# A change to a kernel

A Trainium2 kernel in raw Bass. Each change is traced through the code before it is run; then its result is given, and at the end why.

## The inputs

From the reference program:

~~~python
kernel_name = 'mk_adaln_d1_jaxref_r8_3658cc'
_drawn_inputs = setup_inputs
def setup_inputs(seed: int=0):
    np.random.seed(seed)
    _w = jnp.asarray
    def _L0_attn_setup():
        import jax, jax.numpy as jnp
        import numpy as np
        N_HEAD = 16
        EPS = 1e-06
        def _linear_attention(q, k, v):
            B, H, D = (q.shape[1], q.shape[2], q.shape[3])
            def step(carry, qkv_t):
                S, z = carry
                qt, kt, vt = qkv_t
                S = S + kt[..., :, None] * vt[..., None, :]
                z = z + kt
                num = jnp.einsum('bhi,bhij->bhj', qt, S)
                den = jnp.sum(qt * z, axis=-1, keepdims=True)
                return ((S, z), num / (den + EPS))
            S0 = jnp.zeros((B, H, D, D), q.dtype)
            z0 = jnp.zeros((B, H, D), q.dtype)
            _, y = jax.lax.scan(step, (S0, z0), (q, k, v))
            return y
        key = jax.random.key(seed)
        k1, k2, k3 = jax.random.split(key, 3)
        B, T, C = (2, 256, 128)
        x = jax.random.normal(k1, (B, T, C), dtype=jnp.float32)
        w_attn = jax.random.normal(k2, (C, 3 * C), dtype=jnp.float32) * 0.02
        w_proj = jax.random.normal(k3, (C, C), dtype=jnp.float32) * 0.02
        return {'x': x, 'w_attn': w_attn, 'w_proj': w_proj}
    _L0_attn_in = _L0_attn_setup()
    def _L0_ffn_setup():
        import jax, jax.numpy as jnp
        import numpy as np
        D = 128
        H = 512
        E = 8
        B, N = (2, 256)
        key = jax.random.key(seed)
        ks = jax.random.split(key, 5)
        x = jax.random.normal(ks[0], (B, N, D), dtype=jnp.float32)
        W1 = jax.random.normal(ks[1], (E, D, H), dtype=jnp.float32) / np.sqrt(D)
        W2 = jax.random.normal(ks[2], (E, H, D), dtype=jnp.float32) / np.sqrt(H)
        Wg = jax.random.normal(ks[3], (D, E), dtype=jnp.float32) / np.sqrt(D)
        bg = jax.random.normal(ks[4], (E,), dtype=jnp.float32) * 0.01
        return {'x': x, 'W1': W1, 'W2': W2, 'Wg': Wg, 'bg': bg}
    _L0_ffn_in = _L0_ffn_setup()
    _L0_c = _w((lambda *s: np.random.randn(*s).astype(np.float32) * 0.05)(2, 128))
    _L0_wmod = _w((lambda *s: np.random.randn(*s).astype(np.float32) * 0.05)(128, 6 * 128) * 128 ** (-0.5))
    _d = {'L0_attn_x': _L0_attn_in['x'], 'L0_attn_w_attn': _L0_attn_in['w_attn'], 'L0_attn_w_proj': _L0_attn_in['w_proj'], 'L0_ffn_W1': _L0_ffn_in['W1'], 'L0_ffn_W2': _L0_ffn_in['W2'], 'L0_ffn_Wg': _L0_ffn_in['Wg'], 'L0_ffn_bg': _L0_ffn_in['bg'], 'L0_c': _L0_c, 'L0_wmod': _L0_wmod}
    _x0 = _d['L0_attn_x']
    _d['L0_attn_x'] = jax.random.normal(jax.random.fold_in(jax.random.key(seed), 1), (2, 2048, 128), dtype=_x0.dtype)
    del _x0
    return _d
def setup_inputs(seed=0):
    import zlib
    import numpy as np
    out = dict(_drawn_inputs(seed))
    spreads = {}
    factors = {'L0_attn_w_attn': 8.0, 'L0_attn_w_proj': 8.0, 'L0_ffn_bg': 3.051}
    for name, (base, spread) in spreads.items():
        noise = np.random.default_rng([zlib.crc32(name.encode()), seed]).standard_normal(out[name].shape)
        drawn = base * np.exp(spread * noise) if base else spread * noise
        out[name] = jnp.asarray(drawn.astype(out[name].dtype))
    for name, factor in factors.items():
        out[name] = (out[name] * factor).astype(out[name].dtype)
    return out
~~~

## The kernel

This version passes the check below. Parts that the changes do not touch are left out, as marked.

~~~python
from contextlib import ExitStack
import concourse.bass as bass
from concourse import mybir
F32 = mybir.dt.float32
I32 = mybir.dt.int32
ALU = mybir.AluOpType
ACT = mybir.ActivationFunctionType
AX = mybir.AxisListType
B, T, C = 2, 2048, 128
HEADS, HD = 16, 8
E, HID = 8, 512
P = 128
NT = B * T // P
GT = 4
HEAD, TAIL = slice(0, 2 * GT), slice(2 * GT, NT)
FIRST, LAST = (0, 1), (2, 3)
G = NT // GT
L = 64
# ... lines 19 to 23 left out
QUADS = 4
# ... lines 25 to 29 left out
EARLY = GT * (G - 2) - (E - 1)
# ... lines 31 to 35 left out
def wait_ge(eng, sem, value):
    if not isinstance(value, int) or value > 0:
        eng.wait_ge(sem, value)
class Count:
    def __init__(self, eng, sem, before=0):
        self.eng, self.sem, self.before, self.n = eng, sem, before, 0
# ... lines 42 to 47 left out
def build(nc, x, w_attn, w_proj, w1, w2, wg, bg, c, wmod, out):
    sorted_rows = nc.dram_tensor("sorted_rows", ((E * EXPERT_TILES + 1) * P, ROW), F32, kind="Internal").ap()
    with ExitStack() as ctx:
        def sb(name, shape, dt=F32):
            return ctx.enter_context(nc.sbuf_tensor(name, shape, dt))
# ... lines 53 to 66 left out
        c_exp = sb("c_exp", [P, B])
        c_silu = sb("c_silu", [P, B])
        c_bc = sb("c_bc", [P, B, P])
        sa_col = sb("sa_col", [P, B])
        ca1_col = sb("ca1_col", [P, B])
        mod_bc = sb("mod_bc", [P, B, 4, C])
        gate_a = sb("gate_a", [P, B, 2, C])
        gate_s = sb("gate_s", [P, B, 2, C])
        ident = sb("ident", [P, P])
        ones = sb("ones", [P, P])
        zeros = sb("zeros", [P, ROW])
        upper = sb("upper", [P, P])
        block = sb("block", [P, P])
        block_b = sb("block_b", [P, B, 4 * HD])
        quad_head = sb("quad_head", [P, QUADS])
        causal = sb("causal", [P, QUADS, L])
        iota_tok = sb("iota_tok", [1, E, NT])
        iota_tile = sb("iota_tile", [1, ROUNDS * RING, E])
        prefer = sb("prefer", [P, GT, E])
        stats = sb("stats", [P, NT, 6])
        mean = sb("mean", [P, NT])
        var = sb("var", [P, NT])
        diff = sb("diff", [P, NT])
        root = sb("root", [P, NT])
        rstd, shift = sb("rstd", [P, NT]), sb("shift", [P, NT])
        minus_half = sb("minus_half", [P, GT])
        stats2 = sb("stats2", [P, GT, 6])
        mean2, diff2, var2, guess2, newton2, rstd2 = (
            sb(n, [P, GT]) for n in ("mean2", "diff2", "var2", "guess2", "newton2", "rstd2"))
        xhat = sb("xhat", [P, GT, C])
# ... lines 97 to 102 left out
        k_t = [sb(f"k_t{n}", [P, GT * P]) for n in range(2)]
        k_q = [sb(f"k_q{n}", [P, QUADS, GT * P]) for n in range(2)]
        q_m = [sb(f"q_m{n}", [P, QUADS, GT * P]) for n in range(2)]
# ... lines 106 to 113 left out
        probs = sb("probs", [P, 2, B, QUADS, QUADS * L])
# ... lines 115 to 158 left out
        w1_cur = [k_q[0][:, n, :] for n in range(WBUFS)]
        w2_cur = [k_q[1][:, n, :].rearrange("p (k c) -> p k c", k=HC) for n in range(WBUFS)]
# ... lines 161 to 166 left out
        x_in = [sem(f"x_in{g}") for g in range(G)]
        c_in, wmod_in, wqkv_in, wproj_in, wgate_in, w1_in, w2_in = (
            sem(n) for n in ("c_in", "wmod_in", "wqkv_in", "wproj_in", "wgate_in", "w1_in", "w2_in"))
        consts, masks = sem("consts"), sem("masks")
        c_exp_done, c_ready, cols_mm, mod_mm, quad_ready, mod_out, gate_chain, gates_ready = (
            sem(n) for n in ("c_exp_done", "c_ready", "cols_mm", "mod_mm", "quad_ready", "mod_out", "gate_chain",
# ... lines 173 to 177 left out
        eq_ready, ek_ready, q_ready, k_ready, qm_ready = (
            sem(n) for n in ("eq_ready", "ek_ready", "q_ready", "k_ready", "qm_ready"))
        v_ready, kn_ready, kq_ready, qz_ready, inv_ready, inv_mm, rden_ready = (
            sem(n) for n in ("v_ready", "kn_ready", "kq_ready", "qz_ready", "inv_ready", "inv_mm", "rden_ready"))
# ... lines 182 to 184 left out
        var2_ready, guess2_ready, norm2_ready, centred, plain_ready = (
            sem(n) for n in ("var2_ready", "guess2_ready", "norm2_ready", "centred", "plain_ready"))
# ... lines 187 to 208 left out
        def _(sp):
# ... lines 210 to 212 left out
            for g in range(G):
# ... lines 214 to 217 left out
            def tile_of(n):
                return sp.value_load(t_row_i[0:1, n:n + 1] if isinstance(n, int) else t_row_i[0:1, bass.ds(n, 1)],
                                     min_val=0, max_val=E * EXPERT_TILES)
            def fetch(tile, row, there):
                sp.dma_start(row, sorted_v[bass.ds(tile, 1)].rearrange("o p c -> p (o c)")).then_inc(there, 16)
            def load(n, ring):
                tile = tile_of(n)
                if not isinstance(n, int) or n >= RING * OPEN:
# ... lines 226 to 228 left out
            sp.wait_ge(y_mm, 1 + 4 * (G - 1))
            sp.wait_ge(score_mm, 16 * (G - 1))
            for half in range(2):
                sp.wait_ge(scattered[half], 16 * (GT * (G // 2 - 1) + half))
            for n in range(RING):
                load(n, n)
            sp.wait_ge(y_mm, 1 + 4 * G)
# ... lines 236 to 245 left out
            with sp.Fori(OPEN, ROUNDS - 1) as k:
# ... lines 247 to 253 left out
        def _(pool):
# ... lines 255 to 263 left out
            bl = block[:].rearrange("p (h j) -> p h j", j=HD)
# ... lines 265 to 267 left out
            nc.gpsimd.affine_select(out=bl, in_=bl, compare_op=ALU.is_ge, fill=0.0, base=HD - 1,
                                    pattern=[[HD, HEADS], [0, HD]], channel_multiplier=-1).then_inc(masks, 1)
            chain.link(nc.gpsimd.memset(causal[:], 1.0))
            for half in range(2):
                rows = slice(L * half, L * half + L)
                nc.gpsimd.affine_select(out=causal[rows], in_=causal[rows], compare_op=ALU.is_ge, fill=0.0, base=0,
                                        pattern=[[0, QUADS], [1, L]], channel_multiplier=-1).then_inc(masks, 1)
                pool.wait_ge(masks, 2 + half)
            for n in range(2):
                nc.gpsimd.memset(v_m[n][:], 0.0).then_inc(masks, 1)
            for n in range(2):
                nc.gpsimd.memset(k_q[n][:], 0.0).then_inc(masks, 1)
            for n in range(2):
                nc.gpsimd.memset(k_n[n][:], 0.0).then_inc(masks, 1)
# ... lines 282 to 287 left out
            nc.gpsimd.iota(iota_tok[:], pattern=[[0, E], [P, NT]], base=0, channel_multiplier=0,
                           allow_small_or_imprecise_dtypes=True).then_inc(masks, 1)
            nc.gpsimd.iota(iota_tile[:], pattern=[[1, ROUNDS * RING], [0, E]], base=0, channel_multiplier=0,
                           allow_small_or_imprecise_dtypes=True).then_inc(masks, 1)
            nc.gpsimd.iota(prefer[:], pattern=[[0, GT], [-1, E]], base=E, channel_multiplier=0,
                           allow_small_or_imprecise_dtypes=True).then_inc(masks, 1)
            nc.gpsimd.iota(counts[:], pattern=[[REGION, E], [0, GT + 1]], base=0, channel_multiplier=0,
                           allow_small_or_imprecise_dtypes=True).then_inc(masks, 1)
            nc.gpsimd.iota(region[:], pattern=[[REGION, E]], base=0, channel_multiplier=0,
                           allow_small_or_imprecise_dtypes=True).then_inc(masks, 1)
# ... lines 298 to 302 left out
            nc.gpsimd.memset(carry[:, :, 0:1], 0.0).then_inc(masks, 1)
            gates = Count(pool, gate_chain)
            pool.wait_ge(var_ready, 2)
            nc.gpsimd.tensor_tensor(root[:, TAIL], var[:, TAIL], minus_half[:, 0:1].broadcast_to([P, NT - 2 * GT]), ALU.pow
                                    ).then_inc(root_ready, 1)
            pool.wait_ge(probs_ready, 2)
            for b in range(B):
                g_in = mod_bc[:, b, 0:4:3, :]
                gates.link(nc.gpsimd.tensor_scalar(gate_s[:, b], g_in, 0.0, None, ALU.is_ge))
                gates.link(nc.gpsimd.tensor_scalar(gate_s[:, b], gate_s[:, b], 2.0, -1.0, ALU.mult, ALU.add))
                gates.link(nc.gpsimd.tensor_tensor(gate_a[:, b], gate_s[:, b], g_in, ALU.mult))
                gates.link(nc.gpsimd.tensor_scalar(gate_a[:, b], gate_a[:, b], MOD_MIN, None, ALU.max))
                gates.link(nc.gpsimd.tensor_tensor(g_in, gate_a[:, b], gate_s[:, b], ALU.mult))
            pool.wait_ge(wproj_in, 16)
            for b in range(B):
                last = nc.gpsimd.tensor_tensor(wproj_b[:, b], wproj[:], mod_bc[:, b, 0], ALU.mult)
# ... lines 319 to 321 left out
            for n in range(2):
                nc.gpsimd.tensor_copy(row_buf[n][:, :, 2 * C:3 * C].rearrange("p (b s) c -> p b s c", b=B),
                                      mod_bc[:, :, 3, :].unsqueeze(2).broadcast_to([P, B, 2, C])
# ... lines 325 to 328 left out
            def route_norm(r, par):
                ready = r + 1 if isinstance(r, int) else pool.to_reg(r + 1)
                x1, h2 = row_buf[par][:, :, C:2 * C], row_buf[par][:, :, 0:C]
                pool.wait_ge(masks, 2)
                pool.wait_ge(norm2_ready, ready)
                nc.gpsimd.tensor_tensor(h2, x1, mean2[:].unsqueeze(2).broadcast_to([P, GT, C]), ALU.subtract
                                        ).then_inc(centred, 1)
                pool.wait_ge(masks, 2)
                pool.wait_ge(centred, ready)
                nc.gpsimd.tensor_tensor(h2, h2, rstd2[:].unsqueeze(2).broadcast_to([P, GT, C]), ALU.mult
                                        ).then_inc(plain_ready, 1)
            def route_scatter(r, par):
                there = r + 1 if isinstance(r, int) else pool.to_reg(r + 1)
                pool.wait_ge(gate_rows, 2)
                pool.wait_ge(slots_ready, there)
                for t in range(GT):
# ... lines 345 to 357 stand in the diff
            route_scatter(G - 2, 0)
            def rows_out(n, ring):
                ready = n + 1 if isinstance(n, int) else pool.to_reg(n + 1)
                pool.wait_ge(gate_rows, 2)
                pool.wait_ge(yrow_ready, ready)
                pool.indirect_dma_start(out_rows, bass.IndirectOffsetOnAxis(ap=slot_token[ring][:], axis=0),
                                        y_row[ring], None, bounds_check=B * T - 1, oob_is_err=False
                                        ).then_inc(row_out[ring], 16)
            for n in range(RING * OPEN):
                if n == SCATTER_AT:
                    route_scatter(G - 1, 1)
                rows_out(n, n % RING)
            with pool.Fori(OPEN, ROUNDS - 1) as k:
# ... lines 371 to 375 left out
        def _(act):
# ... lines 377 to 383 left out
            def front_norm(f):
                if not isinstance(f, int) or f:
                    if isinstance(f, int) and f == 2:
# ... lines 387 to 393 left out
            def front_ht(f):
                act.wait_ge(xt_mm, f + 1)
                for b in range(B):
                    cols = slice(2 * P * b, 2 * P * b + 2 * P)
# ... lines 398 to 400 left out
            def front_exp(f, chain):
# ... lines 402 to 407 left out
                act.wait_ge(k_ready, f)
                nc.scalar.activation(exp_k[:], relu_k[:], ACT.Exp, scale=-1.0).then_inc(ek_ready, 1)
            def masked_q(f, par):
                act.wait_ge(q_ready, f + 1)
                for a in range(QUADS):
                    last = nc.scalar.activation(q_m[par][:, a, :], q_t[par][:], ACT.Copy, scale=quad_head[:, a:a + 1])
                last.then_inc(qm_ready, 1)
            def front_v(f, par):
                act.wait_ge(v_mm, f + 1)
                nc.scalar.activation(v_n[par][:], F0[:].rearrange("p (n c) -> p n c", n=CHUNKS), ACT.Copy)
                for half in range(2):
                    rows = slice(L * half, L * half + L)
                    for a in range(2):
                        at = HD * (2 * half + a)
                        last = nc.scalar.activation(
                            v_m[par][rows, :, a, :].rearrange("p n (q r) -> p n q r", q=QUADS)[:, :, :, at:at + HD],
# ... lines 424 to 429 stand in the diff
                    last = nc.scalar.activation(k_q[par][rows, q, :], k_t[par][rows, :], ACT.Copy)
                last.then_inc(kq_ready, 1)
            def front_kn(f, par):
                act.wait_ge(kt_mm, f + 1)
                for half in range(2):
                    rows = slice(L * half, L * half + L)
                    last = nc.scalar.activation(
                        k_n[par][rows].rearrange("p n (q h r) -> p n q h r", q=QUADS, h=2)[:, :, :, half, :],
                        F1[rows].rearrange("p (n q r) -> p n q r", n=CHUNKS, q=QUADS), ACT.Copy)
                last.then_inc(kn_ready, 1)
            def front_rden(f, par):
                act.wait_ge(inv_mm, f + 1)
                nc.scalar.activation(rden[par][:], F2[:], ACT.Copy).then_inc(rden_ready, 1)
            def route_turned(r):
                act.wait_ge(h2t_mm, r + 1)
                nc.scalar.activation(h2_t[:], F0[:], ACT.Copy).then_inc(h2t_ready, 1)
            def step(g, par, chain, front=True, norm=True, route=True):
                f, fpar = g + 1, 1 - par
                if front:
# ... lines 449 to 461 stand in the diff
            act.wait_ge(norm_ready, 1)
            front_norm(0)
            front_ht(0)
            act.wait_ge(quad_ready, 1)
            front_exp(0, chain)
# ... lines 467 to 472 stand in the diff
            step(0, 0, chain, route=False)
            before = chain.n
            with act.Fori(0, G // 2 - 2) as k:
                step(2 * k + 1, 1, Count(act, act_chain, before + 4 * k))
                step(2 * k + 2, 0, Count(act, act_chain, before + 4 * k + 2))
            chain.n = before + 2 * (G - 4)
            step(G - 3, 1, chain)
            step(G - 2, 0, chain, norm=False)
            step(G - 1, 1, None, front=False, norm=False)
            nc.scalar.activation(gelu_warm[:], c_col[:, 0:1], ACT.Gelu_apprx_tanh)
            def pick_w1(n, wbuf, code, j):
# ... lines 484 to 495 left out
            def load_code(codes, k):
                return act.value_load(codes[0:1, k:k + 1] if isinstance(k, int) else codes[0:1, bass.ds(k, 1)],
                                      min_val=0, max_val=E ** RING - 1)
            act.wait_ge(w1_in, 16)
            act.wait_ge(score_mm, 16 * (G - 1))
# ... lines 501 to 506 left out
            for n in range(RING * OPEN):
                hidden(n, n % 2)
                if n == TURN_AT + 1:
                    route_turned(G - 1)
# ... lines 511 to 532 left out
            with act.Fori(OPEN, ROUNDS - 1) as k:
# ... lines 534 to 536 left out
        def _(dve):
            V = nc.vector
            chain = Count(dve, dve_chain)
            def spread(st, mean, diff, var, chain):
# ... lines 541 to 543 left out
                V.tensor_scalar(mean, mean, 0.5, None, ALU.mult)
                V.tensor_scalar(var, var, 1.0 / C, EPS, ALU.mult, ALU.add)
                chain.link(V.tensor_tensor(diff, diff, diff, ALU.mult))
                return V.scalar_tensor_tensor(out=var, in0=diff, scalar=0.25, in1=var, op0=ALU.mult, op1=ALU.add)
            def newton(rstd, guess, tmp, var, chain):
                chain.link(V.tensor_tensor(tmp, guess, guess, ALU.mult))
                chain.link(V.tensor_tensor(tmp, tmp, var, ALU.mult))
                chain.link(V.tensor_scalar(tmp, tmp, -0.5, 1.5, ALU.mult, ALU.add))
                return V.tensor_tensor(rstd, guess, tmp, ALU.mult)
# ... lines 553 to 560 left out
            def first_rstd(tiles):
                chain.link(newton(rstd[:, tiles], root[:, tiles], diff[:, tiles], var[:, tiles], chain))
                V.scalar_tensor_tensor(out=shift[:, tiles], in0=mean[:, tiles], scalar=-1.0, in1=rstd[:, tiles],
                                       op0=ALU.mult, op1=ALU.mult).then_inc(norm_ready, 1)
# ... lines 565 to 567 left out
            chain.link(V.tensor_tensor(c_silu[:], c_col[:], c_exp[:], ALU.mult))
            dve.wait_ge(consts, 2)
            for b in range(B):
                last = V.tensor_scalar(c_bc[:, b, :], ones[:], c_silu[:, b:b + 1], None, ALU.mult)
            last.then_inc(c_ready, 1)
            first_spread(range(2), HEAD)
            dve.wait_ge(cols_mm, 1)
            V.tensor_copy(sa_col[:], F1[:, 0:B])
            V.tensor_scalar(ca1_col[:], F1[:, B:2 * B], 1.0, None, ALU.add)
            V.tensor_copy(bg_bc[:], F2[:, 0:E])
            dve.wait_ge(root_ready, 1)
            chain.link(V.reciprocal(root[:, HEAD], root[:, HEAD]))
            first_rstd(HEAD)
            dve.wait_ge(masks, 1)
            chain.link(V.tensor_reduce(quad_head[:], block[:].rearrange("p (q a j) -> p a q j", q=QUADS, a=QUADS
                                                                       )[:, :, :, 0], AX.X, ALU.add))
            for b in range(B):
                last = V.tensor_copy(block_b[:, b].rearrange("p (a j) -> p a j", j=HD),
                                     quad_head[:].unsqueeze(2).broadcast_to([P, QUADS, HD]))
            last.then_inc(quad_ready, 1)
            V.memset(den[:, 0:1], 0.0).then_inc(y_ready, 2)
            V.memset(den[:, 1:2], 0.0).then_inc(x1_ready, 1)
            first_spread(range(2, G), TAIL)
            dve.wait_ge(mod_mm, 1)
            for b in range(B):
                last = V.tensor_copy(mod_bc[:, b].rearrange("p k c -> p (k c)"), [S0, S1][b][:])
                last.then_inc(probs_ready, 1)
            dve.wait_ge(masks, 3)
            def front_elu_q(f, par):
                dve.wait_ge(eq_ready, f + 1)
                V.scalar_tensor_tensor(out=q_t[par][:], in0=F1[:], scalar=0.0, in1=exp_q[:], op0=ALU.max,
                                       op1=ALU.add).then_inc(q_ready, 1)
            def front_elu_k(f, par):
                dve.wait_ge(ek_ready, f + 1)
                V.scalar_tensor_tensor(out=k_t[par][:], in0=F2[:], scalar=0.0, in1=exp_k[:], op0=ALU.max,
                                       op1=ALU.add).then_inc(k_ready, 1)
            def first_z_and_rden(chain):
                dve.wait_ge(k_ready, 1)
                for b in range(B):
                    cols = slice(2 * P * b, 2 * P * b + 2 * P)
                    last = V.tensor_tensor_scan(z_t[0][:, cols], ones[:, 0:1].broadcast_to([P, 2 * P]),
                                                k_t[0][:, cols], 0.0, ALU.mult, ALU.add)
                chain.link(last)
                V.tensor_tensor(qz[:], z_t[0][:], q_t[0][:], ALU.mult).then_inc(qz_ready, 1)
                rden_and_slots(0, 0, 0, chain, True, False)
            def core_probs(g, s, b, quads=range(QUADS)):
                wait_ge(dve, y_mm, 4 * g + 2 * s - 1)
                for q in quads:
                    dve.wait_ge(score_mm, 16 * g + 8 * s + 4 * b + q + 1)
                    V.tensor_tensor(probs[:, s, b, q, :], score_bank[q % 2][:, 0:QUADS * L],
                                    causal[:].rearrange("p a t -> p (a t)"), ALU.mult).then_inc(probs_ready, 1)
            def core_state(g, u):
                dve.wait_ge(kv_mm, 4 * g + u + 1)
                V.tensor_tensor(state[:, u % 2].rearrange("p b (h r) -> p b h r", h=2),
                                ST[:, 0:B * 2 * HD].rearrange("p (b r) -> p b r", r=2 * HD).unsqueeze(2).broadcast_to(
                                    [P, B, 2, 2 * HD]),
                                block_b[:].rearrange("p b (h r) -> p b h r", h=2), ALU.mult
                                ).then_inc(state_ready, 1)
            def core_y(g, par, u):
# ... lines 627 to 631 left out
                V.tensor_tensor(y_n[:, s, :, L * half:L * half + L],
                                y_bank[half][:, 0:2 * L].rearrange("p (b t) -> p b t", b=B), r,
                                ALU.mult).then_inc(y_ready, 1)
            def core_x1(g, par, turn):
                if par:
                    dve.wait_ge(scattered[1], 16 * GT * turn + 16)
                elif not isinstance(g, int) or g:
                    dve.wait_ge(scattered[0], 16 * GT * turn)
                if not isinstance(g, int) or g:
# ... lines 641 to 644 left out
            def route_stats(r, par, chain):
# ... lines 646 to 648 left out
                if not isinstance(r, int) or r:
                    dve.wait_ge(plain_ready, r)
# ... lines 651 to 655 left out
            def route_modulate(r, par, chain, norm=False):
                if norm:
                    for t in range(GT):
                        last = V.tensor_scalar(row_buf[par][:, t, 0:C], row_buf[par][:, t, C:2 * C],
                                               mean2[:, t:t + 1], rstd2[:, t:t + 1], ALU.subtract, ALU.mult)
                    chain.link(last)
                else:
                    dve.wait_ge(plain_ready, r + 1)
                h2 = row_buf[par][:, :, 0:C].rearrange("p (b s) c -> p b s c", b=B)
                chain.link(V.tensor_tensor(h2, h2, mod_bc[:, :, 2, :].unsqueeze(2).broadcast_to([P, B, 2, C]),
                                           ALU.mult))
                V.tensor_tensor(h2, h2, mod_bc[:, :, 1, :].unsqueeze(2).broadcast_to([P, B, 2, C]),
                                ALU.add).then_inc(h2_ready, 1)
            def z_and_argmax(f, par, r, chain, front, route):
                def scan(b):
                    return V.tensor_tensor_scan(z_t[par][:, 2 * P * b:2 * P * b + 2 * P],
                                                ones[:, 0:1].broadcast_to([P, 2 * P]),
                                                k_t[par][:, 2 * P * b:2 * P * b + 2 * P],
                                                z_t[1 - par][:, 2 * P * b + 2 * P - 1:2 * P * b + 2 * P],
                                                ALU.mult, ALU.add)
                if route:
                    dve.wait_ge(logit_mm, r + 1)
                    a = V.tensor_tensor(logit[:], LOGIT.rearrange("p (n e) -> p n e", e=E),
                                        bg_bc[:].unsqueeze(1).broadcast_to([P, GT, E]), ALU.add)
                if front:
                    dve.wait_ge(k_ready, f + 1)
                chain.link(a if route else None, scan(0) if front else None)
                if route:
                    a = V.tensor_reduce(best[:], logit[:], AX.X, ALU.max)
                chain.link(a if route else None, scan(1) if front else None)
                if route:
                    a = V.tensor_tensor(logit[:], logit[:], best[:].unsqueeze(2).broadcast_to([P, GT, E]), ALU.is_ge)
                if front:
                    V.tensor_tensor(qz[:], z_t[par][:], q_t[par][:], ALU.mult).then_inc(qz_ready, 1)
                if route:
                    chain.link(a)
                    chain.link(V.tensor_tensor(logit[:], logit[:], prefer[:], ALU.mult))
                    chain.link(V.tensor_reduce(best[:], logit[:], AX.X, ALU.max))
                    V.tensor_tensor(onehot[:], logit[:], best[:].unsqueeze(2).broadcast_to([P, GT, E]),
                                    ALU.is_equal).then_inc(onehot_ready, 1)
            def rden_and_slots(f, r, par, chain, front, route):
                if front:
                    dve.wait_ge(den_mm, f + 1)
                    b = V.tensor_scalar(den[:], F2[:, 0:GT * HEADS], DEN_EPS, None, ALU.add)
                if route:
                    dve.wait_ge(rank_mm, r + 1)
                    a = V.tensor_copy(counts[:, :, 1:GT + 1], TOTAL.rearrange("p (n e) -> p e n", e=E))
                chain.link(a if route else None, b if front else None)
                if front:
                    b = V.reciprocal(den_inv[:], den[:])
                if route:
                    a = V.tensor_tensor_scan(place[:].rearrange("p e n -> p (e n)"),
                                             carry[:].rearrange("p e n -> p (e n)"),
                                             counts[:].rearrange("p e n -> p (e n)"), 0.0, ALU.mult, ALU.add)
                chain.link(a if route else None, b if front else None)
                if route and isinstance(r, int) and r == G - 1:
                    V.tensor_copy(tail_i[:], place[0:1, :, GT]).then_inc(tails_ready, 1)
                if route:
                    a = V.tensor_tensor(pick_row[:], RANK.rearrange("p (n e) -> p n e", e=E),
                                        place[:, :, 0:GT].rearrange("p e n -> p n e"), ALU.add)
                if front:
                    V.tensor_copy(qz[:].rearrange("p (n j) -> p n j", j=HD),
                                  den_inv[:].unsqueeze(2).broadcast_to([P, GT * HEADS, HD])).then_inc(inv_ready, 1)
                if route:
                    chain.link(a)
                    a = V.tensor_tensor(pick_row[:], pick_row[:], onehot[:], ALU.mult)
                    V.tensor_copy(counts[:, :, 0:1], place[:, :, GT:GT + 1])
                    chain.link(a)
                    chain.link(V.tensor_reduce(slot_f[:], pick_row[:], AX.X, ALU.add))
                    V.tensor_copy(slot_i[par][:], slot_f[:]).then_inc(slots_ready, 1)
            LINKS = 3 + 3 + 1 + 7 + 7
            def step(g, par, turn, chain, front=True, route=True):
                f, fpar = g + 1, 1 - par
                n = chain.n
                core_probs(g, 0, 1, LAST)
                if route:
                    route_stats(g - 1, 1 - par, chain)
                core_y(g, par, 0)
                if not front:
                    early_full(chain)
                    core_state(g, 2)
                    core_probs(g, 1, 0, FIRST)
                if route:
                    route_newton(g - 1, chain)
                if front:
                    front_elu_q(f, fpar)
                    front_elu_k(f, fpar)
                    core_state(g, 2)
                    core_probs(g, 1, 0, FIRST)
                core_probs(g, 1, 0, LAST)
                core_y(g, par, 1)
                if route:
                    route_modulate(g - 1, 1 - par, chain)
                core_probs(g, 1, 1, FIRST)
                if not front:
                    early_table(chain)
                core_probs(g, 1, 1, LAST)
                core_state(g, 3)
                z_and_argmax(f, fpar, g - 1, chain, front, route)
                core_y(g, par, 2)
                if front:
                    core_state(g, 4)
                    core_probs(f, 0, 0, FIRST)
                rden_and_slots(f, g - 1, 1 - par, chain, front, route)
                if front:
                    core_probs(f, 0, 0, LAST)
                core_y(g, par, 3)
                if front:
                    core_state(f, 1)
                    core_probs(f, 0, 1, FIRST)
                else:
                    first_w2()
                core_x1(g, par, turn)
                if front and route:
                    assert chain.n - n == LINKS, chain.n - n
# ... lines 771 to 779 left out
            step(0, 0, 0, chain, route=False)
            dve.wait_ge(masks, 15)
            dve.wait_ge(gates_ready, 1)
            before = chain.n
            with dve.Fori(0, G // 2 - 1) as k:
                step(2 * k + 1, 1, k, Count(dve, dve_chain, before + 2 * LINKS * k))
                step(2 * k + 2, 0, k + 1, Count(dve, dve_chain, before + 2 * LINKS * k + LINKS))
            chain.n = before + LINKS * (G - 2)
            def early_full(chain):
                chain.link(V.scalar_tensor_tensor(out=cnt[:], in0=place[0:1, :, GT], scalar=-float(P), in1=region[:],
                                                  op0=ALU.add, op1=ALU.subtract))
                chain.link(V.tensor_tensor(r_cmp[:], cnt[:].unsqueeze(2).broadcast_to([1, E, NT]), iota_tok[:],
                                           ALU.is_ge))
                chain.link(V.tensor_reduce(full_e[:], r_cmp[:], AX.X, ALU.add))
                V.tensor_scalar(tiles_e[:], full_e[:], -1.0, float(EXPERT_TILES), ALU.mult, ALU.add)
                chain.link(V.tensor_tensor_scan(full_cum[:], ones[0:1, 0:1].broadcast_to([1, E]), full_e[:], 0.0,
                                                ALU.mult, ALU.add))
            def early_table(chain):
                n = OPEN * RING
                chain.link(V.tensor_tensor(t_cmp[:, 0:n], full_cum[:].unsqueeze(1).broadcast_to([1, n, E]),
                                           iota_tile[:, 0:n], ALU.is_le))
                a = V.tensor_tensor(t_skip[:, 0:n], t_cmp[:, 0:n], tiles_e[:].unsqueeze(1).broadcast_to([1, n, E]),
                                    ALU.mult)
                chain.link(a, V.tensor_reduce(t_exp[:, 0:n], t_cmp[:, 0:n], AX.X, ALU.add))
                a = V.tensor_reduce(t_row[:, 0:n], t_skip[:, 0:n], AX.X, ALU.add)
                chain.link(a, V.tensor_tensor(
                    digits[:, 0:n].rearrange("o (k r) -> o k r", r=RING),
                    t_exp[:, 0:n].rearrange("o (k r) -> o k r", r=RING),
                    eights[:].unsqueeze(1).broadcast_to([1, OPEN, RING]), ALU.mult))
                V.tensor_tensor(t_row_i[:, 0:EARLY], t_row[:, 0:EARLY], iota_tile[:, 0:EARLY, 0], ALU.add
                                ).then_inc(early_rows, 1)
                chain.link(V.tensor_reduce(code[:, 0:OPEN], digits[:, 0:n].rearrange("o (k r) -> o k r", r=RING), AX.X,
# ... lines 812 to 819 left out
            def late_rest(chain):
                chain.link(V.tensor_tensor(cnt[:], place[0:1, :, GT], region[:], ALU.subtract))
                chain.link(V.tensor_tensor(r_cmp[:], cnt[:].unsqueeze(2).broadcast_to([1, E, NT]), iota_tok[:],
                                           ALU.is_gt))
                chain.link(V.tensor_reduce(tiles_e[:], r_cmp[:], AX.X, ALU.add))
# ... lines 825 to 827 left out
                chain.link(V.tensor_tensor_scan(tiles_cum[:], ones[0:1, 0:1].broadcast_to([1, E]), tiles_e[:],
                                                float(EARLY), ALU.mult, ALU.add))
            def late_table(chain):
                k = OPEN - 1
                n, rounds = slice(RING * k, RING * ROUNDS), ROUNDS - k
                tiles = RING * rounds
                chain.link(V.tensor_tensor(t_cmp[:, n], tiles_cum[:].unsqueeze(1).broadcast_to([1, tiles, E]),
                                           iota_tile[:, n], ALU.is_le))
                a = V.tensor_tensor(t_skip[:, n], t_cmp[:, n], done_step[:].unsqueeze(1).broadcast_to([1, tiles, E]),
                                    ALU.mult)
                chain.link(a, V.tensor_reduce(t_exp[:, n], t_cmp[:, n], AX.X, ALU.add))
                a = V.tensor_reduce(t_row[:, n], t_skip[:, n], AX.X, ALU.add)
# ... lines 840 to 842 left out
                chain.link(a, V.tensor_tensor(
                    digits[:, n].rearrange("o (k r) -> o k r", r=RING),
                    t_exp[:, n].rearrange("o (k r) -> o k r", r=RING),
                    eights[:].unsqueeze(1).broadcast_to([1, rounds, RING]), ALU.mult))
                late = slice(EARLY, RING * ROUNDS)
                V.tensor_scalar(t_row_i[:, late], t_row[:, late], float(E * EXPERT_TILES), None, ALU.min
                                ).then_inc(rows_ready, 1)
                chain.link(V.tensor_reduce(code[:, k:ROUNDS], digits[:, n].rearrange("o (k r) -> o k r", r=RING), AX.X,
                                           ALU.add))
                V.tensor_copy(t_code[:, k:ROUNDS], code[:, k:ROUNDS]).then_inc(codes_ready, 1)
            def load_code(codes, k):
                return dve.value_load(codes[0:1, k:k + 1] if isinstance(k, int) else codes[0:1, bass.ds(k, 1)],
# ... lines 855 to 859 left out
            def finish(n, par, ring, bank, k):
                if isinstance(n, int) and RING <= n < RING * OPEN:
                    row = own_row[n - RING]
                    dve.wait_ge(own_in[n - RING], 16)
                else:
                    row = slot_row[ring]
                    dve.wait_ge(row_in[ring], 16 if isinstance(n, int) and n < RING else 16 * k + 16 - 16 * (OPEN - 1))
# ... lines 867 to 869 left out
                V.tensor_tensor(y_gated[par], down_bank[bank][:, 0:C], row[:, 2 * C:3 * C], ALU.mult
# ... lines 871 to 884 left out
            step(G - 1, 1, G // 2 - 1, chain, front=False)
            route_stats(G - 1, 1, chain)
# ... lines 887 to 889 left out
            route_newton(G - 1, chain)
            early_slot(0)
            dve.wait_ge(norm2_ready, G)
            route_modulate(G - 1, 1, chain, norm=True)
            for n in range(1, LOGITS_AT):
                early_slot(n)
            z_and_argmax(G, 0, G - 1, chain, False, True)
            for n in range(LOGITS_AT, RANK_AT):
                early_slot(n)
            rden_and_slots(G, G - 1, 1, chain, False, True)
# ... lines 900 to 919 left out
            with dve.Fori(OPEN + 1, ROUNDS - 1) as k:
# ... lines 921 to 923 left out
        def _(pe):
# ... lines 925 to 940 left out
            def front_x(f):
                pe.wait_ge(xhat_ready, f + 1)
                pe.wait_ge(v_ready, f)
                if not isinstance(f, int) or f >= 1:
# ... lines 945 to 948 left out
            def front_qkv(f):
# ... lines 950 to 954 left out
                wv = wqkv[:, 2 * C:3 * C].rearrange("p (q h r) -> p q h r", q=QUADS, h=2)
# ... lines 956 to 960 left out
            def front_kt(f, par):
                pe.wait_ge(k_ready, f + 1)
                eye = ident[:].rearrange("p (q h r) -> p q h r", q=QUADS, h=2)
                for n in range(CHUNKS):
                    for half in range(2):
                        last = mm(F1[L * half:L * half + L, n * L:(n + 1) * L], k_t[par][:, n * L:(n + 1) * L],
                                  eye[:, :, half, :], start=True, stop=True)
                last.then_inc(kt_mm, 1)
            def front_den(f):
                pe.wait_ge(qz_ready, f + 1)
                for t in range(GT):
                    for j in range(4):
                        rows = slice(32 * j, 32 * j + 32)
                        last = mm(F2[rows, HEADS * t:HEADS * t + HEADS], qz[:, t * P + 32 * j:t * P + 32 * j + 32],
                                  block[:].rearrange("p (h j) -> p h j", j=HD)[:, :, 0], start=True, stop=True)
                last.then_inc(den_mm, 1)
            def front_inv(f):
                pe.wait_ge(inv_ready, f + 1)
                for t in range(GT):
                    last = nc.tensor.transpose(F2[:, t * P:(t + 1) * P], qz[:, t * P:(t + 1) * P], ident[:])
                last.then_inc(inv_mm, 1)
            def core_scores(g, par, s, b, quads=range(QUADS)):
                t = 2 * b + s
                if s == 0 and b == 0:
                    pe.wait_ge(qm_ready, g + 1)
                    pe.wait_ge(kq_ready, g + 1)
                for q in quads:
                    pe.wait_ge(probs_ready, 16 * g + 8 * s + 4 * b + q + 1)
                    for n in range(2):
                        tok = t * P + n * L
                        for half in range(2):
                            last = mm(score_bank[q % 2][L * half:L * half + L, 2 * L * n:2 * L * n + 2 * L],
                                      k_q[par][:, q, tok:tok + L], q_m[par][:, 2 * half:2 * half + 2, tok:tok + L],
                                      start=True, stop=True)
                    last.then_inc(score_mm, 1)
            def core_across(g, par, u):
                s, half = u // 2, u % 2
                pe.wait_ge(y_ready, 4 * g + u + 1)
                if u == 0:
                    pe.wait_ge(kn_ready, g + 1)
                    pe.wait_ge(v_ready, g + 1)
                pe.wait_ge(state_ready, 4 * g + u + 1)
                for b in range(B):
                    n = 2 * (2 * b + s) + half
                    for q in range(QUADS):
                        last = mm(ST[32 * q:32 * q + 32, 2 * HD * b:2 * HD * (b + 1)],
                                  k_n[par][:, n, 32 * q:32 * q + 32], v_n[par][:, n, 2 * HD * q:2 * HD * (q + 1)],
                                  start=False, stop=True, skip_group_check=True)
                last.then_inc(kv_mm, 1)
                for b in range(B):
                    tok = (2 * b + s) * P + half * L
                    for q in range(QUADS):
                        rows = slice(32 * q, 32 * q + 32)
                        mm(y_bank[half][rows, b * L:b * L + L], state[rows, half, b, :], q_t[par][rows, tok:tok + L],
                           start=(b == 0), stop=False, skip_group_check=True)
# ... lines 1016 to 1022 stand in the diff
                    for a in range(2):
                        for q in range(QUADS):
                            last = mm(y_bank[half][32 * q:32 * q + 32, b * L:b * L + L],
                                      v_m[par][:, 2 * (2 * b + s) + half, a, 32 * q:32 * q + 32],
                                      probs[:, s, b, q, (2 * half + a) * L:(2 * half + a + 1) * L], start=False,
                                      stop=(a == 1), skip_group_check=True)
                last.then_inc(y_mm, 1)
            def core_proj(g, front, route):
                if route:
                    pe.wait_ge(slots_ready, g)
                elif front:
# ... lines 1034 to 1039 left out
            def route_turn(r, par, front=False):
                pe.wait_ge(h2_ready, r + 1)
                if front:
# ... lines 1043 to 1046 left out
            def route_logits(r):
                pe.wait_ge(h2t_ready, r + 1)
                for t in range(GT):
                    for j in range(4):
                        rows = slice(32 * j, 32 * j + 32)
                        last = mm(LOGIT[rows, t * E:(t + 1) * E], h2_t[:, t * P + 32 * j:t * P + 32 * j + 32], wg_sb[:],
                                  start=True, stop=True)
                last.then_inc(logit_mm, 1)
            def route_rank(r):
                pe.wait_ge(onehot_ready, r + 1)
                hot = onehot[:].rearrange("p n e -> p (n e)")
                for out_of, table in ((RANK, upper), (TOTAL, ones)):
                    for j in range(4):
                        rows = slice(32 * j, 32 * j + 32)
                        last = mm(out_of[rows], table[:, rows], hot, start=True, stop=True)
                last.then_inc(rank_mm, 1)
            def step(g, par, front=True, route=True):
                f, fpar = g + 1, 1 - par
                core_scores(g, par, 0, 1, LAST)
                if front:
                    front_x(f)
                core_within(g, par, 0)
                if front:
                    front_qkv(f)
                core_across(g, par, 1)
                core_scores(g, par, 1, 0, FIRST)
                core_scores(g, par, 1, 0, LAST)
                core_within(g, par, 1)
                if front:
                    front_kt(f, fpar)
                core_across(g, par, 2)
                core_scores(g, par, 1, 1, FIRST)
                if route:
                    route_turn(g - 1, 1 - par, front)
                core_scores(g, par, 1, 1, LAST)
                if route:
                    route_logits(g - 1)
                core_within(g, par, 2)
                core_across(g, par, 3)
                if front:
                    core_scores(f, fpar, 0, 0, FIRST)
                    front_den(f)
                if route:
                    route_rank(g - 1)
                core_within(g, par, 3)
                if front:
                    core_scores(f, fpar, 0, 0, LAST)
                    core_across(f, fpar, 0)
                    core_scores(f, fpar, 0, 1, FIRST)
                    front_inv(f)
                core_proj(g, front, route)
            front_x(0)
            pe.wait_ge(wqkv_in, 16)
            front_qkv(0)
            front_kt(0, 0)
            front_den(0)
            front_inv(0)
            core_scores(0, 0, 0, 0)
            core_across(0, 0, 0)
# ... lines 1106 to 1114 stand in the diff
                    row = own_row[n - RING]
                    pe.wait_ge(own_in[n - RING], 16)
                else:
                    row = slot_row[ring]
                    pe.wait_ge(row_in[ring], 16 if isinstance(n, int) and n < RING else 16 * k + 16 - 16 * (OPEN - 1))
                wait_ge(pe, col_ready, n - 1)
                nc.tensor.transpose(turn_bank[ring % 2][:, 0:P], row[:, 0:C], ident[:]).then_inc(row_mm, 1)
            def expert_up(n, par, wbuf):
                pe.wait_ge(w1c_ready, n + 1)
                pe.wait_ge(col_ready, n + 1)
                wait_ge(pe, gelu_ready, n - 1)
# ... lines 1126 to 1137 left out
            pe.wait_ge(rden_ready, G)
# ... lines 1139 to 1141 left out
            for n in range(RING * OPEN):
                if n == LOGITS_AT:
                    route_logits(G - 1)
                if n == RANK_AT:
                    route_rank(G - 1)
                expert_turn(n + 2, (n + 2) % RING, (n + 2) // RING)
                expert_up(n + 1, (n + 1) % 2, (n + 1) % WBUFS)
                if n == TURN_AT:
                    route_turn(G - 1, 1)
# ... lines 1151 to 1160 left out
            with pe.Fori(OPEN, ROUNDS - 1) as k:
# ... lines 1162 to 1184 left out
~~~

## The check

Each version is built for the chip and then run in the instruction-level simulator with its race detector on. The run must end, and the outputs must be finite and agree with the reference within bounds. A version can fail by a data race, a semaphore race, a deadlock, NaN or inf, wrong values, a read of memory that it has not written, or a refusal by the build. The simulator fills memory that was never written with NaN and refuses most reads of bytes that still belong to an earlier tile. The race detector takes semaphore waits and drains, with what follows from them, as order. Queue order serves between TensorE's matmuls and transposes, except in the row-tile case below; on another engine it does not order a compute instruction's write after an earlier compute instruction's read, whatever the distance. It also counts as data races, when nothing orders them, two engines on one PSUM bank and 32-partition quadrant, reads included; two matmuls from different row tiles of one tiling mode into one bank and quadrant; and two Pool instructions in which different Q7 cores both read or both write the same 16 partitions, the cores being counted from each operand's start partition. A wait on an engine's compute instruction covers its earlier compute instructions. Most reads of SBUF or PSUM bytes last written under another tensor's name are refused, padding included.

## Change 1, to the kernel above

~~~diff
--- before.py
+++ after.py
@@ -345,13 +345,23 @@
                     pool.indirect_dma_start(sorted_rows,
                                             bass.IndirectOffsetOnAxis(ap=slot_i[par][:, t:t + 1], axis=0),
                                             row_buf[par][:, t, :], None).then_inc(scattered[par], 16)
+            def front_kq(f, par):
+                there = f + 1 if isinstance(f, int) else pool.to_reg(f + 1)
+                pool.wait_ge(masks, 7)
+                pool.wait_ge(plain_ready, there - 2 if isinstance(f, int) else pool.to_reg(f - 1))
+                pool.wait_ge(k_ready, there)
+                for q in range(QUADS):
+                    rows = slice(32 * q, 32 * q + 32)
+                    last = nc.gpsimd.tensor_copy(k_q[par][rows, q, :], k_t[par][rows, :])
+                last.then_inc(kq_ready, 1)
+                pool.wait_ge(kq_ready, there)
             def route(r, par):
                 route_root(r)
                 route_norm(r, par)
+                front_kq(r + 2, par)
                 route_scatter(r, par)
-            with pool.Fori(0, G // 2 - 1) as k:
-                route(2 * k, 0)
-                route(2 * k + 1, 1)
+            for r in range(G - 2):
+                route(r, r % 2)
             route_root(G - 2)
             route_norm(G - 2, 0)
             route_root(G - 1)
@@ -424,6 +434,7 @@
                             F0[rows].rearrange("p (n q a j) -> p n q a j", n=CHUNKS, q=QUADS, a=2)[:, :, :, a, :],
                             ACT.Copy)
                 last.then_inc(v_ready, 1)
+            def first_kq(f, par):
                 act.wait_ge(k_ready, f + 1)
                 for q in range(QUADS):
                     rows = slice(32 * q, 32 * q + 32)
@@ -449,13 +460,16 @@
                     front_ht(f)
                     front_exp(f, chain)
                     front_v(f, fpar)
+                    if not route:
+                        first_kq(f, fpar)
+                if route:
+                    route_turned(g - 1)
+                if front:
+                    masked_q(f, fpar)
                     front_kn(f, fpar)
                 if norm:
                     front_norm(f + 1)
-                if route:
-                    route_turned(g - 1)
-                if front:
-                    masked_q(f, fpar)
+                if front:
                     front_rden(f, fpar)
             act.wait_ge(var_ready, 1)
             nc.scalar.activation(root[:, HEAD], var[:, HEAD], ACT.Sqrt).then_inc(root_ready, 1)
@@ -467,6 +481,7 @@
             act.wait_ge(masks, 9)
             masked_q(0, 0)
             front_v(0, 0)
+            first_kq(0, 0)
             front_norm(1)
             front_kn(0, 0)
             front_rden(0, 0)
@@ -1016,7 +1031,6 @@
             def core_within(g, par, u):
                 s, half = u // 2, u % 2
                 masked = 2 + 16 * g + 8 * s + 8
-                masked = masked if isinstance(masked, int) else pe.to_reg(masked)
                 pe.wait_ge(masks, 5)
                 pe.wait_ge(probs_ready, masked)
                 for b in range(B):
@@ -1106,9 +1120,8 @@
             core_scores(0, 0, 0, 1, FIRST)
             pe.wait_ge(gates_ready, 1)
             step(0, 0, route=False)
-            with pe.Fori(0, G // 2 - 1) as k:
-                step(2 * k + 1, 1)
-                step(2 * k + 2, 0)
+            for g in range(1, G - 1):
+                step(g, g % 2)
             step(G - 1, 1, front=False)
             def expert_turn(n, ring, k):
                 if isinstance(n, int) and RING <= n < RING * OPEN:
~~~

### Trace

1. Hunks, in order.
- Pool: new `front_kq(f, par)` copies four 32-partition slices of `k_t[par]` into `k_q[par]`, with waits on `masks`, `plain_ready`, `k_ready` and its own `kq_ready`. `route` calls it with `r + 2`. The `Fori` becomes `for r in range(G - 2)`.
- ScalarE: the k_q copies leave `front_v` and become `first_kq`.
- ScalarE `step`: `first_kq` runs only when `not route`; `route_turned` and `masked_q` move ahead of `front_kn`; `front_norm` comes after it.
- ScalarE prologue: `first_kq(0, 0)` is added.
- PE: the `to_reg` goes, and the `Fori` becomes `for g in range(1, G - 1)`.

2. Trip counts. NT = 2*2048/128 = 32 and G = 8. The old Pool loop had k = 0, 1, 2, so r = 0..5 with parity r%2; `range(6)` gives the same. The old PE loop gave g = 1..6 with parities 1,0,1,0,1,0; `range(1, 7)` with `g % 2` matches. In `core_within`, `masked` is an int: 26 for g=1, s=0, up to 2+96+8+8 = 114 for g=6, s=1. Step 7 already took the int path. The counts agree.

3. Are all `kq_ready` increments produced? ScalarE gives f=0 (prologue) and f=1 (`step(0, 0, chain, route=False)`, fpar 1). Pool gives f=2..7 with par = r%2 = f%2. That makes eight, and `core_scores` waits for g+1 up to 8. Every slot parity agrees.

4. Two engines increment `kq_ready`: can Pool's third overtake ScalarE's second? Pool waits `k_ready` >= 3 for f=2. That comes from `front_elu_k(2)`, which waits `ek_ready` 3. `front_exp(2)` raises it on ScalarE in step 1, after `first_kq(1, 1)` of step 0. A wait on an engine's compute instruction covers its earlier compute instructions, so the increment to 2 precedes the increment to 3. No semaphore race.

5. Pool copies and Q7 cores. For q=1 the copy starts at partition 32, so its core 0 serves 32..47, while the preceding 128-partition multiply in `route_norm` has core 2 there. The Trainium skill's GPSIMD page says consecutive Pool instructions are no barrier between cores. The added wait is `plain_ready` >= `there - 2`: for r=0, there=3, value 1; for r=5, there=8, value 6. That is exactly the increment of `route_norm(r)` just before. Among the four copies the partitions are disjoint. The closing `pool.wait_ge(kq_ready, there)` settles them before any later Pool instruction. Both edges are fenced.

6. The zero fill. Counting `masks`: block 1, causal 2 and 3, v_m 4 and 5, k_q 6 and 7, k_n 8 and 9. `masks` >= 7 covers both k_q memsets, whose cores differ from the copies'. ScalarE's `first_kq(0, 0)` stands after `act.wait_ge(masks, 9)`. The off-quadrant rows stay zero, since each copy writes the same rows as before.

7. May Pool overwrite `k_q[par]` while PE still reads f-2? For f=2, `k_ready` 3 comes from VectorE step 1, after its step 0 ran `core_probs(0, 1, 1, LAST)`, which waits `score_mm` 16. Those are all the scores of g=0. For f=7, step 6 follows step 5's wait for `score_mm` 96. ScalarE's old write of k_q[0] is ordered through `ek_ready`, as in step 4. Ordered.

8. May VectorE overwrite `k_t[par]` before Pool has read it? The write for f+2 is in VectorE step f+1, which first waits for scores of g=f+1. PE issued those after its wait on `kq_ready` >= f+2, which exceeds f+1. For f=2 the write is for f=4 in step 3, and `score_mm` there implies `kq_ready` 4. The read is finished.

9. Operand legality: float32 SBUF to SBUF on GpSimd, [32, 512] on both sides, starts 0/32/64/96, no PSUM. The ISA needs nothing more here.

10. Deadlock over Pool's new blocking wait? In VectorE step r+1 the order is `route_stats(r)`, `route_newton(r)`, `front_elu_k(r+2)`, then `route_modulate(r)`, which needs `plain_ready` r+1. Pool does norm(r) before `front_kq(r+2)`, so modulate is fed. Pool's scatter(r) waits `slots_ready` r+1, at the end of the same step, after PE's scores for f=r+2 need `kq_ready` r+3. Pool delivers that first. `core_x1` in step r+1 needs only earlier scatters. No cycle for r=0, 2 or 5.

11. The ScalarE reorder. `route_turned(g-1)` waits `h2t_mm` g. PE reaches `route_turn` after `front_kt(f)` and `core_across(g, 2)`, needing `kn_ready` and `qm_ready` only for g. `masked_q` and `front_kn` for f are needed at the end of the step, and `front_rden(f)` stays last. The wait in `route_turn` under `if front:` is left out. It writes F0, whose earlier reader is `front_v(f)`, still ahead on ScalarE; that hidden line decides whether this closes.

12. What did the old order cover? `h2t_ready` formerly covered `front_kn`'s read of F1, and now it does not. If LOGIT lay in F1, `route_logits` could meet that read. LOGIT, RANK and TOTAL are defined in left-out lines. ST cannot hold them, since it accumulates with `start=False` and a starting matmul clears the bank's bits. F0, freed by `route_turned` itself, fits the `h2t_ready` wait. So F0 is consistent with the printed code, and F1 is not excluded.

13. Other moved accesses. `front_kn` waits `kt_mm` f+1, which follows PE's earlier reads of `k_n[par]` for f-2. The next F1 write by `front_qkv` follows `core_across(f, fpar, 0)`, which waits `kn_ready`. `masked_q` writes `q_m[par]` after `q_ready` f+1, behind all f-2 scores. `front_norm(f+1)` only runs later, and its `xhat_ready` serves the next PE step. The dropped ScalarE `k_ready` wait in later steps guarded only the k_q copies; `exp_k` keeps its own in `front_exp`.

14. Tail reuse. `w1_cur` is a view of k_q[0]; ScalarE waits `score_mm` 112, which is every g=6 score and so Pool's f=6 copy. `w2_cur` is k_q[1], whose last Pool copy precedes the g=7 scores that VectorE awaits before `first_w2()`. Both are ordered.

15. Weighing. Values are unchanged and all printed hazards close. The riskiest new access is Pool's 32-partition copy behind a full-width Pool instruction, closed by `pool.wait_ge(plain_ready, ...)` and `pool.wait_ge(kq_ready, there)`. The remaining doubt is the hidden bank of LOGIT against the later `front_kn`, which would be a data race. The forecast is a pass.

Verdict before the run: it passes the check (chance of passing: 77 in 100).

### Result

The version failed with a data race.

~~~text
RaceCondition: Serialization hazard (Pool instruction with Q7 core 2 reading SBUF partitions 32-47 then Pool instruction with Q7 core 0 reading SBUF partitions 32-47): the earlier instruction completes at semaphore $171 >= 64 and engine Pool has only waited for $171 >= 0 when the current instruction issues; two Q7 cores both reading, or both writing, the same 16 SBUF partitions at the same time can corrupt data and hang the Pool engine (seen on trn2 hardware). Make the Pool engine wait for the earlier instruction's completion before it issues the current one.
Earlier instruction:
I-760 :  PL DMACopy out=[dt.float32@sorted_rows_set:[[392, 33920], [1, 392]]] in=[dt.float32@row_buf0_set+1176:[[1568, 128], [1, 392]], dt.int32@slot_i0_set+3:[[4, 128], [1, 1]], R[Pool_last_index_758]] queue=qPoolDynamic mode=Copy oob_is_err=True cce_op=AluOpType.bypass single_packet=False ant_dge_precooked=False  update:S[scattered0]+=16
Current instruction:
I-773 :  PL TensorCopy out=[dt.float32@k_q1_set+66048:[[2048, 32], [1, 512]]] in=[dt.float32@k_t1_set+16384:[[512, 32], [1, 512]]] 
~~~

## Trying a fix

The message pairs I-760, an indirect DMA of `route_scatter(0, 0)` reading `slot_i0` over 128 partitions, with I-773, the q=1 copy of `front_kq(3, 1)` from `k_t1`. Core 2 serves partitions 32-47 in the DMA, core 0 in the copy. Pool has waited for `scattered0` >= 0, while four increments of 16 complete at 64. The `plain_ready` wait, like `kq_ready`, covers no DMA completion. The added call `front_kq(r + 2, par)` set this off. Pool must wait for all four DMAs of scatter r-1 before any copy: 64, 128, 192 on `scattered[0]`, and 80, 144 on `scattered[1]`, whose printed waits carry an extra 16. Inside `front_kq` one wait serves all five later rounds, and earlier scatters follow.

~~~diff
--- before.py
+++ after.py
@@ -350,4 +350,6 @@
                 pool.wait_ge(masks, 7)
                 pool.wait_ge(plain_ready, there - 2 if isinstance(f, int) else pool.to_reg(f - 1))
+                if f > 2:
+                    pool.wait_ge(scattered[1 - par], 16 * (GT * ((f - 1) // 2) + 1 - par))
                 pool.wait_ge(k_ready, there)
                 for q in range(QUADS):
~~~

Before its copies, Pool now waits for every DMA of the previous scatter, and `kq_ready` already fences the copies from the next one. The DMAs need nothing that follows on Pool, so no cycle forms. Later increments of the same semaphore are issued after the wait. The extra 16 on `scattered[1]` is a small counting risk, supported by SP and `core_x1`. The failing run had passed the first routed step, which makes a hidden LOGIT race unlikely. Chance of passing: 88 in 100.

The patched version passed the check.

The run confirms that waiting for the previous round's scatter removes the reported hazard and exposes no second fault; the patched version was not run on a chip. The patch cures the fault. The copies of rounds 1 to 5 can no longer overlap the previous scatter, while `route_norm` still can. The unrolled loops and the moved copies stay. The extra 16 on `scattered[1]` is read from printed waits, since its source is left out.

## Why change 1 failed

The check decides it: different Q7 cores must not both read the same 16 partitions unless the earlier instruction's completion has been awaited, and a DMA completes on its own semaphore. Before the change the printed norm instructions between two scatters started at partition 0, so each core kept its own partitions.

The Trainium skill's TensorE page gives strict FIFO order per Q7, which by itself does not order core 0's copy behind core 2's read, and the wait on `plain_ready` between them does not count as the DMA's completion in this check.

The trace in hindsight. Step 5 went wrong: "Both edges are fenced." It named the right hazard and the right map, but took the preceding multiply as the only earlier Pool instruction that mattered. It assumed without checking that `plain_ready` settled everything queued before it.

A search for waits on `scattered` would have shown the gap. SP's stand before the expert loads. VectorE's in `core_x1` comes, for r=1, after `k_ready` 4 in the same step, so Pool's `k_ready` wait does not bring it along. The same order recurs for later r.

Step 15 repeated the error by calling the copy closed.

Step 12 left open a possible second race over the bank of LOGIT. It is not in the message, and the patched version, which keeps the changed ScalarE order in `step`, raised nothing there. The recounted semaphore values in steps 3, 4, 7 and 8 hold.

To carry over. When a Pool compute instruction is added to a queue that also issues DMAs, compare the Q7 cores, counted from each operand's start partition. Where a different core reads 16 partitions that an earlier indirect DMA's instruction also reads, or writes 16 that it also writes, look for a semaphore wait, direct or through another engine, or an explicit drain of Pool, that covers that DMA's completion. A wait on a later compute instruction does not count as the DMA's completion in this check.
